# A change to a kernel

A Trainium2 kernel in raw Bass. Each change is traced through the code before it is run; then its result is given, and at the end why.

## The inputs

The reference program's inputs, by name, type and shape:

~~~text
x: float32 [3125, 256]
src: int32 [53125]
dst: int32 [53125]
edge_weight: float32 [53125]
L0_gnn_W: float32 [256, 256]
L0_gnn_bias: float32 [256]
L0_ffn_W_gat: float32 [256, 16]
L0_ffn_att_src: float32 [4, 4]
L0_ffn_att_dst: float32 [4, 4]
L0_ffn_b_gat: float32 [16]
L0_ffn_ln_gamma: float32 [16]
L0_ffn_ln_beta: float32 [16]
L0_ffn_W1: float32 [4, 256, 512]
L0_ffn_b1: float32 [4, 512]
L0_ffn_W2: float32 [4, 512, 256]
L0_ffn_b2: float32 [4, 256]
L0_ffn_edge_index: int32 [2, 32768]
~~~

## The kernel

This version passes the check below. Parts that the changes do not touch are left out, as marked.

~~~python
import concourse.bass as bass
from concourse import mybir
from contextlib import ExitStack
P = 128
class Steps:
    def __init__(self, engine, sem):
        self.engine, self.sem, self.value, self.offset = engine, sem, 0, 0
    def mark(self, instruction):
        self.value += 1
        instruction.then_inc(self.sem, 1)
    def wait(self):
        self.engine.wait_ge(self.sem, self.value + self.offset)
    def wait_but_last(self):
        self.engine.wait_ge(self.sem, self.value + self.offset - 1)
    def done(self, instruction):
        self.mark(instruction)
        self.wait()
    def enter(self, index, per_turn):
        self.begun, self.per_turn, self.offset = self.value, per_turn, index * per_turn
    def leave(self, turns):
        assert self.value == self.begun + self.per_turn, self.value - self.begun
        self.value, self.offset = self.begun + turns * self.per_turn, 0
def gnn_moe_kernel(nc, x, src, dst, edge_weight, W, bias, W_gat, att_src, att_dst, b_gat,
                   ln_gamma, ln_beta, W1, b1, W2, b2, edge_index, out):
    F32, I32, F16, BF16 = mybir.dt.float32, mybir.dt.int32, mybir.dt.float16, mybir.dt.bfloat16
    ALU, ACT, AX = mybir.AluOpType, mybir.ActivationFunctionType, mybir.AxisListType.X
    ds = bass.ds
    N, D = x.shape
    KD = D // P
    NT = -(-N // P)
    N_LAST = N - (NT - 1) * P
    NP_ = NT * P
    E1 = src.shape[0]
    G = 26
    NG = -(-E1 // (P * G))
    C1 = NG * G
    C1_FULL = E1 // P
    E1_TAIL = E1 - P * C1_FULL
    PARTS = 6
    PAIRS = G // 2
    U = 8
    DU = 3
    K1 = -(-((P * C1 + (P - 1) * NT) // P) // U) * U
    L = -(-(P * G + 2 * (P - 1) * NT) // P // 2) * 2
    EX, _, HID = W1.shape
    KH = HID // P
    HEADS = att_src.shape[0]
    CH = HEADS * EX
    ROW = CH + 2 * HEADS
    E2 = edge_index.shape[1]
    C2E = E2 // P
    C2 = NT + C2E
# ... lines 53 to 67 left out
    T5 = 5
# ... lines 69 to 71 left out
    LN_EPS = 1e-5
# ... lines 73 to 81 left out
    with ctx:
        def sb(name, shape, dt=F32):
            return ctx.enter_context(nc.sbuf_tensor(name, shape, dt))
        def sem(name):
            return ctx.enter_context(nc.semaphore(name))
        h_dram = nc.dram_tensor("h_rows", [NP_, D], F32, kind="Internal").ap()
# ... lines 88 to 91 left out
        xs = sb("xs", [P, NT, D])
        big_t = sb("big_t", [P, KD * NP_])
        big_w = sb("big_w", [P, 2 * EX * KD * HID])
        big_h = sb("big_h", [P, 2 * KH * BLK])
        big_g = sb("big_g", [P, max(C2G * ROW, (C2T + 1) * NT)])
# ... lines 97 to 99 left out
        def part(place, start, shape, dt=F32):
            n = 1
            for s in shape:
                n *= s
            words = n if dt in (F32, I32) else -(-n // 2)
            assert start + words <= place.shape[1], (place.shape, start, shape)
            v = place[:, start:start + words]
            if dt is not F32:
                v = v.bitcast(dt)
            if len(shape) == 2:
                v = v.rearrange("p (a b) -> p a b", b=shape[1])
            elif len(shape) == 3:
# ... lines 112 to 120 stand in the diff
        rsel, n_ = part(big_t, n_, [U2, NT])
        same, n_ = part(big_t, n_, [U2, P], F16)
        ocol, n_ = part(big_t, 0, [U2, C2], F16)
        olane2, n_ = part(big_t, n_, [U2, P], F16)
        oval2, n_ = part(big_t, n_, [U2, P], F16)
        W1_sb, n_ = part(big_w, 0, [KD, EX, HID])
        W2_sb, _ = part(big_w, n_, [EX, KH, D])
        cum1, _ = part(big_w, 0, [NT, C1], F16)
        OH, n_ = part(big_w, 0, [C2T, NT], BF16)
        CT, n_ = part(big_w, n_, [C2T, NT], BF16)
        TK = C2T // 3
        key_rows, _ = part(big_w, n_, [3, 2 * P], F16)
        key_rows = key_rows.rearrange("p b (v e) -> p b v e", v=2)[0:TK, :, :, :]
# ... lines 134 to 136 left out
        GT, _ = part(big_g, 0, [C2G, ROW])
        ochunk, n_ = part(big_g, 0, [PAIRS, L * 2], BF16)
        pay_sides = [part(place, start, [PARTS, PAIRS * L * 2], BF16)[0] for place, start in ((big_g, n_), (big_t, 0))]
        def pay_hot(side, c):
            v = pay_sides[side].rearrange("p v (h l e) -> p v h l e", l=L, e=2)
            return v[:, :, c // 2, :, c % 2]
        PT, _ = part(big_g, 0, [C2T + 1, NT])
        wt1, n_ = part(big_g, 3 * NT * NG, [C1])
        rest1, n_ = part(big_g, n_, [C1])
        loc1, n_ = part(big_g, n_, [C1], I32)
        low1, n_ = part(big_g, n_, [C1], I32)
        high1, n_ = part(big_g, n_, [C1], I32)
        y_sb, _ = part(big_y, 0, [2, TB * D])
        y_sb = y_sb.rearrange("p s (t d) -> p s t d", d=D)
        h_out, _ = part(big_y, 0, [T5, D])
        olT = (olT0, part(big_y, 0, [U2, P])[0])
        idx_s, n_ = part(region, 0, [K1], I32)
        w_s, n_ = part(region, n_, [K1])
        loc_s, n_ = part(region, n_, [K1])
        pack_i, n_ = part(region, n_, [K1], I32)
        n_sorting = n_
        lane1, n_ = part(region, n_, [C1], F16)
        chunk1, n_ = part(region, n_, [C1], F16)
        pay16, n_ = part(region, n_, [PARTS, C1], BF16)
        n_ranked = n_
        dst1, n_ = part(region, n_, [C1], I32)
        tile1, n_ = part(region, n_, [C1])
        n_tiled = n_
        src1, n_ = part(region, n_, [C1], I32)
        place1, n_ = part(region, n_, [C1])
        tmp1, n_ = part(region, n_, [C1], I32)
        lo2, n_ = part(region, n_ranked, [C2T])
        hi2, n_ = part(region, n_, [C2T])
        assert n_ <= n_tiled
        val2, n_ = part(region, n_, [C2T + LOOPS * U2])
        ol1, n_ = part(region, n_, [CG, P], BF16)
        pos2, n_ = part(region, n_sorting, [C2T])
        lane2, n_ = part(region, n_, [C2T + LOOPS * U2])
        col2, n_ = part(region, n_, [C2T + LOOPS * U2])
        tmp2, n_ = part(region, n_, [C2T])
        tmp2i, n_ = part(region, n_, [C2T], I32)
        SCANS = 4 * HEADS
        sums_part, _ = part(region, 0, [SCANS, C2])
        ad_e, n_ = part(region, 0, [HEADS, C2])
        e_e, n_ = part(region, n_, [HEADS, C2])
        f_e, n_ = part(region, n_, [HEADS, C2])
        s_e, n_ = part(region, n_, [HEADS, C2])
        keep, n_ = part(region, n_, [C2])
        drop_f, n_ = part(region, n_, [C2])
        drop_r, n_ = part(region, n_, [C2])
        ident = sb("ident", [P, P])
        tri = sb("tri", [P, P])
        ones = sb("ones", [P, P])
        iota16 = sb("iota16", [P, 512], F16)
        iota_k = sb("iota_k", [P, K1])
# ... lines 192 to 194 left out
        w_sb = sb("w_sb", [P, KD, D])
        wgat_sb = sb("wgat_sb", [P, KD, CH])
# ... lines 197 to 200 left out
        mv = sb("mv", [P, NT, 2])
        rstd = sb("rstd", [P, 4, NT])
        eps_c = sb("eps_c", [P, 1])
        xn = sb("xn", [P, T5, D])
        xnT = sb("xnT", [P, T5, KD, P])
        bucket = sb("bucket", [P, 6, NT])
        bucket_i = sb("bucket_i", [P, NT], I32)
# ... lines 208 to 213 stand in the diff
        stats, _ = part(rank2, 0, [NT, 6])
        tri16 = sb("tri16", [P, P], F16)
# ... lines 216 to 218 left out
        end_col = sb("end_col", [NT, 1])
        geq = part(big_y, T5 * D, [K1])[0][0:NT, :]
        tile_of_chunk = sb("tile_of_chunk", [1, K1], I32)
        big_m = sb("big_m", [P, U * (D + P)])
        msgs, n_ = part(big_m, 0, [U, D])
        S1, _ = part(big_m, n_, [U, P])
        cnt = [part(big_m, i * NT * NG, [NT, NG])[0] for i in range(6)]
        cnt_i, _ = part(big_m, 6 * NT * NG, [NT, NG], I32)
        by_g = [part(big_g, i * NT * NG, [NG, NT])[0] for i in range(3)]
        key2 = sb("key2", [P, C2], I32)
        src2 = sb("src2", [P, C2], I32)
# ... lines 230 to 237 left out
        key_tile, _ = part(starts, 0, [C2], I32)
        node_sums, n_ = part(big_m, 0, [NT, ROW])
        agg, n_ = part(big_m, n_, [NT, CH])
        agg2, n_ = part(big_m, n_, [NT, CH])
# ... lines 242 to 245 left out
        gT, n_ = part(big_g, 0, [NT, P])
        gT = gT[0:EX, :, :]
        diag, n_ = part(big_g, n_, [8, P])
        y_in = [part(place, i * EX * D, [EX, D])[0] for place, slots in ((big_h, 4), (big_w, 8), (big_t, 6)) for i in range(slots)]
# ... lines 250 to 265 stand in the diff
            table_ready table_sent gat_free
            up_mm up_free down_mm down_taken y_ready
# ... lines 268 to 270 left out
        S = {n: sem(n) for n in names}
        h_sent = [sem(f"h_sent{u}") for u in range(T5)]
# ... lines 273 to 280 left out
        def _(sp):
            sp.wait_ge(S["pads_set"], 1)
            for place, array, landed in ((src1, src, "ld_src"), (dst1, dst, "ld_dst"), (wt1, edge_weight, "ld_wt")):
# ... lines 284 to 291 stand in the diff
            for i, v in enumerate((att_src, att_dst)):
                sp.dma_start(att_b[:, i, :], v.rearrange("h e -> (h e)").unsqueeze(0).to_broadcast([P, CH])).then_inc(S["ld_w"], 16)
            for i, v in enumerate((ln_gamma, ln_beta, b_gat)):
                sp.dma_start(gam_b[:, i, :], v.unsqueeze(0).to_broadcast([P, CH])).then_inc(S["ld_w"], 16)
            with nc.allow_non_contiguous_dma(reason="2048 bias words, once"):
# ... lines 297 to 308 stand in the diff
            sp.wait_ge(S["moved_mm"], 2 + NG)
            def load_rows(k, side):
# ... lines 311 to 324 left out
            sp.dma_start(gat_dram.rearrange("(t p) r -> p t r", p=P), GT[:, 0:NT, :]).then_inc(S["table_sent"], 16)
# ... lines 326 to 343 left out
            for t in range(NT):
                sp.wait_ge(S["out_ready"], t + 1)
                rows = P if t < NT - 1 else N_LAST
                sp.dma_start(out[t * P:t * P + rows, :], xs[0:rows, t, :]).then_inc(S["out_sent"], 16)
# ... lines 348 to 351 left out
        def _(pool):
# ... lines 353 to 356 left out
            steps.wait()
            pool.nop().then_inc(S["pads_set"], 1)
# ... lines 359 to 367 left out
            steps.wait()
# ... lines 369 to 372 left out
                                          pattern=[[1, P]], channel_multiplier=-1))
            steps.mark(pool.iota(key2[:, 0:NT], pattern=[[P, NT]], base=0, channel_multiplier=1))
# ... lines 375 to 380 stand in the diff
            pool.nop().then_inc(S["consts"], 1)
# ... lines 382 to 395 stand in the diff
            steps.mark(pool.tensor_scalar(val2[:, 0:C2], src2[:, :], MIDDLE, None, ALU.subtract))
            steps.mark(pool.memset(val2[:, C2T:C2T + NT], 1.0))
            steps.wait()
            pool.wait_ge(S["edges_ready"], 1)
            for u in range(T5):
                pool.wait_ge(h_sent[u], 16 * (NT // T5))
# ... lines 402 to 407 left out
            pool.wait_ge(S["slots_free"], U + K1)
# ... lines 409 to 412 left out
            pool.dma_start(sums_dram.rearrange("(p c) r -> p (c r)", p=P), GT[:, 0:C2, :].rearrange("p c r -> p (c r)")).then_inc(S["sums_sent"], 16)
            pool.wait_ge(S["sums_sent"], 16)
# ... lines 415 to 461 stand in the diff
                act.wait_ge(S["hots_used"], g + 3)
                act.wait_ge(S["group_T_mm"], g + 1)
                nc.scalar.activation(group_sb[:, :, :], bank[3 + side][:, 0:PARTS * L].rearrange("p (v l) -> p v l", v=PARTS),
                                     ACT.Copy).then_inc(S["group_copied"], 1)
            def counts_leave(g):
                act.wait_ge(S["cnt_mm"], g + 2)
                nc.scalar.activation(CT[:, ds(g * CG, CG), :], bank[0][:, 0:CG * NT].rearrange("p (u t) -> p u t", u=CG),
                                     ACT.Copy).then_inc(S["cnt_copied"], 1)
            def group_T_leaves(g):
                act.wait_ge(S["group_T_mm"], g + 2)
                act.wait_ge(S["moved_mm"], g + 2)
                nc.scalar.activation(group_T[:, :, :], turned.rearrange("p (v l) -> p v l", v=PARTS),
                                     ACT.Copy).then_inc(S["group_T_copied"], 1)
# ... lines 475 to 478 left out
            def sort_turn(g, side, first=False):
# ... lines 480 to 486 left out
                nc.scalar.activation(ol1, ol1, ACT.Relu, scale=-2.0, bias=ones[:, 0:1]).then_inc(S["ol_ready"], 1)
# ... lines 488 to 495 left out
            act.wait_ge(S["cnt_copied"], NG + 1)
# ... lines 497 to 499 left out
            def row_hots(i, side):
# ... lines 501 to 503 left out
                nc.scalar.activation(olT[side], rows2[:, side, :, 0, :], ACT.Square, scale=-1.0, bias=iota_p[:, 0:1]).then_inc(S["olT_squares"], 1)
                act.wait_ge(S["olT_squares"], k + 1)
                nc.scalar.activation(olT[side], olT[side], ACT.Relu, scale=-2.0, bias=ones[:, 0:1]).then_inc(S["olT_ready"], 1)
            for u in range(T5):
                act.wait_ge(h_sent[u], 16 * (NT // T5))
            def dest_hots(k):
                last_u = range(DU, U)
                act.wait_ge(S["slots_free"], (k + RANK_0) * U + U)
                for u in last_u:
                    last = nc.scalar.activation(S1[:, u, :], iota16[:, 0:P], ACT.Square, scale=-1.0,
                                                bias=loc_s[:, ds((k + RANK_0) * U + u, 1)])
# ... lines 515 to 548 left out
            def hidden(tokens, e, up_before, down_before):
                act.wait_ge(S["down_mm"], 2 * TB + down_before)
                for j in range(KH):
                    act.wait_ge(S["up_mm"], up_before + (j + 1))
                    nc.scalar.activation(h_ff[:, e % 2, j, 0:tokens], bank[j][:, 0:tokens], ACT.Gelu,
                                         bias=b1_sb[:, e, j:j + 1]).then_inc(S["up_free"], 1)
            def rows(tiles, e, down_before, stored_before):
                if stored_before is not None:
                    act.wait_ge(y_stored[e % 2], stored_before)
                for t in range(tiles):
                    act.wait_ge(S["down_mm"], 2 * TB + down_before + (t + 1))
                    nc.scalar.activation(y_sb[:, e % 2, t, :], bank[4 + t][:, 0:D], ACT.Copy).then_inc(S["down_taken"], 1)
# ... lines 561 to 572 left out
            act.wait_ge(S["ld_w"], 16 * (8 + EX + 1))
# ... lines 574 to 584 left out
            nc.scalar.activation(pair[:, 1, :], pair[:, 0, :], ACT.Sqrt).then_inc(S["std_c"], 1)
# ... lines 586 to 588 left out
            for j in range(GROUPS4):
                tiles = min(4, NT - j * 4)
                act.wait_ge(S["gate_T"], j + 1)
                nc.scalar.activation(gT[:, 4 * j:4 * j + tiles, :],
                                     bank[2 + j % 2][0:EX, 0:tiles * P].rearrange("p (t n) -> p t n", n=P), ACT.Copy).then_inc(S["gate_T_copied"], 1)
                for t in range(4 * j, 4 * j + tiles):
                    if t >= 4:
                        act.wait_ge(S["gb_mm"], t - 3)
# ... lines 597 to 605 stand in the diff
                for k in range(KD):
                    last = nc.tensor.transpose(bank[u][:, k * P:(k + 1) * P], xn[:, u, k * P:(k + 1) * P], ident[:, :])
                last.then_inc(S[f"xn_T_{which}"], 1)
            def project(i, u):
                pe.wait_ge(S[f"xnT_copied_{which}"], T5 + i * T5 + (u + 1))
                pe.wait_ge(S[f"proj_taken_{which}"], i * T5 + (u + 1))
                for k in range(KD):
                    last = nc.tensor.matmul(bank[5 + u % 3][:, 0:width], xnT[:, u, k, :], rhs[:, k, :],
                                            start=(k == 0), stop=(k == KD - 1))
                last.then_inc(S[f"proj_mm_{which}"], 1)
            with pe.Fori(0, NT // T5) as i:
                for u in range(T5 + 1):
                    if u < T5:
                        transpose(i, u)
                    if u:
                        project(i, u - 1)
# ... lines 622 to 630 stand in the diff
            pe.nop().then_inc(S["group_T_mm"], 1)
            pe.nop().then_inc(S["slots_free"], U)
            pe.nop().then_inc(S["cnt_mm"], 1)
            pe.nop().then_inc(S["perm_used"], SUBS)
# ... lines 635 to 653 stand in the diff
                    last = nc.tensor.matmul(bank[3 + side][:, 0:PARTS * L], olane[:, side, c // 2, :, c % 2],
                                            pay_hot(side, c), start=(c == 0), stop=(c == G - 1))
# ... lines 656 to 669 left out
            def sort_turn(g, side, first=False, second=False):
# ... lines 671 to 675 left out
                sum_columns(g, side, range(PAIRS, G)).then_inc(S["hots_used"], 1)
                if not first:
                    move_group(g - 1, 1 - side, start=second)
                pe.wait_ge(S["tile_hots_ready"], g + 1)
# ... lines 680 to 692 left out
            def sum_chunk(turn, u, k=None, by_act=0):
                if k is None:
                    pe.wait_ge(S["onehot_ready"], turn * U + (u + 1 - by_act))
# ... lines 696 to 778 left out
            def exchange(q):
# ... lines 780 to 782 left out
                nc.tensor.transpose(bank[6][0:k, P:2 * P], edge_cols[:, 1, 0:k], ident[:, :]).then_inc(S["cols_T"], 1)
                pe.wait_ge(S["across_ready"], q + 1)
                nc.tensor.transpose(bank[7][:, 0:k], across[0:k, 2, shift:shift + P], ident[0:k, 0:k]).then_inc(S["across_T"], 1)
# ... lines 786 to 821 left out
        def _(dve):
            steps = Steps(dve, S["dve_step"])
            V = nc.vector
            dve.nop().then_inc(S["agg_free"], AGG)
# ... lines 826 to 849 stand in the diff
                    for u in range(T5):
                        t = ds(i * T5 + u, 1)
                        steps.mark(V.bn_stats(stats[:, t, :].rearrange("p a s -> p (a s)"), xs[:, t, :].rearrange("p a d -> p (a d)")))
                    steps.leave(NT // T5)
                steps.wait()
                for t in range(NT):
                    steps.mark(V.bn_aggr(mv[:, t, :], stats[:, t, :]))
                steps.wait()
                inverse_deviation(rstd, mv[:, :, 1], which)
            def apply_turn(i, which, keep_before):
                for u in range(T5):
                    t = ds(i * T5 + u, 1)
                    if keep_before:
                        keep_transposed(i - 1, u)
                    dve.wait_ge(S[f"xn_T_{which}"], i * T5 + (u + 1))
                    V.tensor_scalar(xn[:, u, :], xs[:, t, :].rearrange("p a d -> p (a d)"),
                                    mv[:, t, 0:1].rearrange("p a s -> p (a s)"), rstd[:, 3, t],
                                    ALU.subtract, ALU.mult).then_inc(S[f"xn_ready_{which}"], 1)
# ... lines 868 to 875 stand in the diff
                steps.done(V.tensor_tensor(r[:, 3, :], r[:, 2, :], r[:, 2, :], ALU.mult))
# ... lines 877 to 905 stand in the diff
            total, number, last_, end_, first_ = (bucket[:, i, :] for i in range(5))
            steps.done(V.tensor_scalar(total, cnt[1][:, :, NG - 1], float(P - 1), None, ALU.add))
# ... lines 908 to 911 left out
            dve.nop().then_inc(S["ends_ready"], 1)
# ... lines 913 to 924 left out
            for g in range(NG):
                steps.mark(V.tensor_tensor_scan(by_g[1][:, g, :], ones[:, 0:NT], by_g[0][:, g, :], 0.0, ALU.mult, ALU.add))
            steps.wait()
# ... lines 928 to 936 stand in the diff
            steps.done(V.tensor_tensor(span, by_g[1][:, :, :], span, ALU.subtract))
            steps.done(V.tensor_reduce(global_chunk[:, 0, :], span, AX, ALU.add))
            steps.done(V.tensor_tensor(span, span, cnt[4][:, :, :].rearrange("p b g -> p g b"), ALU.mult))
            steps.done(V.tensor_reduce(global_chunk[:, 1, :], span, AX, ALU.add))
            steps.done(V.tensor_scalar(global_chunk[:, 0, :], global_chunk[:, 0, :], -NO_CHUNK, NO_CHUNK, ALU.mult, ALU.add))
# ... lines 942 to 967 stand in the diff
            steps.done(V.tensor_copy(hi2[:, 0:C2], key_tile))
# ... lines 969 to 975 stand in the diff
            steps.done(V.tensor_single_scalar(tmp1, tmp1, 7, ALU.logical_shift_right))
            steps.mark(V.tensor_copy(chunk1, tmp1))
            steps.wait()
            dve.nop().then_inc(S["ranks_done"], 1)
            def hots_turn(g, side):
# ... lines 981 to 997 left out
                V.tensor_scalar(ogc[:, side, :], iota16[0:L, 0:K1], global_chunk[0:L, 2, ds(g, 1)], None,
                                ALU.is_equal).then_inc(S["ogc_ready"], 1)
                V.tensor_tensor(OH[:, ds(g * CG, CG), :], iota16[:, 0:NT].unsqueeze(1).to_broadcast([P, CG, NT]),
                                hi2[:, ds(g * CG, CG)].unsqueeze(2).to_broadcast([P, CG, NT]), ALU.is_equal).then_inc(S["tile_hots_ready"], 1)
# ... lines 1002 to 1006 left out
            dve.wait_ge(S["moved_mm"], 2 + NG)
# ... lines 1008 to 1013 left out
            def dest_hots(turn, u):
                c = ds(turn * U + u, 1)
                V.tensor_scalar(S1[:, u, :], iota_k[:, 0:P], loc_s[:, c], w_s[:, c], ALU.is_equal, ALU.mult).then_inc(S["onehot_ready"], 1)
# ... lines 1017 to 1286 left out
    args.append(nc.dram_tensor("out_rows", shape, _mybir.dt.float32, kind="ExternalOutput").ap())
    gnn_moe_kernel(nc, *args)
    return _run(nc, [arrays], core_ids=[0]).results[0]["out_rows"]
~~~

## The check

Each version is built for the chip and then run in the instruction-level simulator with its race detector on. The run must end, and the outputs must be finite and agree with the reference within bounds. A version can fail by a data race, a semaphore race, a deadlock, NaN or inf, wrong values, a read of memory that it has not written, or a refusal by the build. The simulator fills memory that was never written with NaN and refuses most reads of bytes that still belong to an earlier tile.

## Change 1, to the kernel above

~~~diff
--- before.py
+++ after.py
@@ -112,9 +112,8 @@
                 v = v.rearrange("p (a b c) -> p a b c", b=shape[1], c=shape[2])
             return v, start + words
         xT, _ = part(big_t, 0, [KD, NP_])
-        ind5, n_ = part(big_t, 0, [T5, C1])
-        at5, n_ = part(big_t, n_, [T5, C1])
-        in5, n_ = part(big_t, n_, [T5, C1])
+        ind1, n_ = part(big_t, 0, [NT, C1], F16)
+        r5, n_ = part(big_t, n_, [T5, C1], F16)
         rows2, n_ = part(big_t, 0, [2, U2, 2 * P], F16)
         rows2 = rows2.rearrange("p s u (v e) -> p s u v e", v=2)
         olT0, n_ = part(big_t, n_, [U2, P])
@@ -208,6 +207,7 @@
         global_chunk = sb("global_chunk", [P, 3, NG])
         ogc = sb("ogc", [L, 2, K1], BF16)
         ident16 = sb("ident16", [P, P], BF16)
+        ident_h = sb("ident_h", [P, P], F16)
         iota2 = sb("iota2", [P, P, 2], F16)
         keyc2 = sb("keyc2", [P, C2T])
         rank2 = sb("rank2", [P, C2T])
@@ -250,16 +250,22 @@
         YS, Y_FIRST = len(y_in), 4
         bank = [ctx.enter_context(nc.psum_tensor(f"bank{i}", [P, 512], F32)) for i in range(8)]
         AGG = 4
+        ranks_p = bank[4][:, 0:C1]
+        before_p, counts_p = (bank[b][:, 0:NT * NG] for b in (5, 6))
         turned = bank[5][0:L, 0:PARTS * P // 2].bitcast(BF16)
+        def turned_a(t):
+            return bank[t // 2 % 2][:, t % 2 * D:(t % 2 + 1) * D]
+        def projected_a(t):
+            return bank[2 + t // 2 % 2][:, t % 2 * D:(t % 2 + 1) * D]
         def agg_bank(u):
             return bank[(0, 1, 4, 5)[u % AGG]][:, 0:D]
         names = """ld_src ld_dst ld_wt ld_x ld_w ld_keys ld_ffw pads_set consts dve_step pool_step
-            counts_ready counts_mm ends_ready ends_mm geq_ready geq_mm
-            var_a std_a xn_ready_a xn_T_a xnT_copied_a proj_mm_a proj_taken_a
+            counts_ready counts_mm ends_ready ends_mm geq_ready geq_mm rank_rows rank_mm
+            sums_a squares_a scale_a var_a std_a xn_ready_a xn_T_a xnT_copied_a proj_mm_a proj_taken_a
             var_b std_b xn_ready_b xn_T_b xnT_copied_b proj_mm_b proj_taken_b xT_done
             hots_ready hots_used group_copied group_T_mm group_T_copied ogc_ready moved_mm
             edges_ready onehot_ready slots_free act_squares act_relu act_onehot_ready agg_free
-            in_ready place_added bias_added ranks_done keys_ready tile_hots_ready
+            bias_added ranks_done keys_ready tile_hots_ready
             squares_ready ol_ready cnt_mm cnt_copied tot2_ready base2_mm places_ready
             keys_T keys_T_copied key_rows_sent olT_squares olT_ready ranked r_mm r_used
             lanes_ready lane_squares lane_hots perm_ready perm_scaled perm_used perm_mm perm_taken
@@ -284,8 +290,8 @@
                 sp.dma_start(place[:, 0:C1_FULL], array[0:P * C1_FULL].rearrange("(p c) -> p c", c=C1_FULL)).then_inc(S[landed], 16)
                 with nc.allow_non_contiguous_dma(reason="the last few edges, one to a partition"):
                     sp.dma_start(place[0:E1_TAIL, C1_FULL:C1], array[P * C1_FULL:E1].rearrange("(p c) -> p c", c=1)).then_inc(S[landed], 16)
-            sp.dma_start(xs[:, 0:NT - 1, :], x[0:(NT - 1) * P, :].rearrange("(t p) d -> p t d", p=P)).then_inc(S["ld_x"], 16)
-            sp.dma_start(xs[0:N_LAST, NT - 1, :], x[(NT - 1) * P:N, :]).then_inc(S["ld_x"], 16)
+            sp.dma_start(key2[:, NT:C2], edge_index[1, :].rearrange("(p c) -> p c", c=C2E)).then_inc(S["ld_keys"], 16)
+            sp.dma_start(src2[:, NT:C2], edge_index[0, :].rearrange("(p c) -> p c", c=C2E)).then_inc(S["ld_keys"], 16)
             sp.dma_start(w_sb[:, :, :], W.rearrange("(k p) n -> p k n", p=P)).then_inc(S["ld_w"], 16)
             sp.dma_start(wgat_sb[:, :, :], W_gat.rearrange("(k p) n -> p k n", p=P)).then_inc(S["ld_w"], 16)
             sp.dma_start(bias_b[:, :], bias.unsqueeze(0).to_broadcast([P, D])).then_inc(S["ld_w"], 16)
@@ -297,12 +303,9 @@
                 for e in range(EX):
                     sp.dma_start(b1_sb[:, e, :], b1[e, :].rearrange("(j p) -> p j", p=P)).then_inc(S["ld_w"], 16)
             sp.dma_start(b2_sb[:, :], b2).then_inc(S["ld_w"], 16)
-            sp.dma_start(key2[:, NT:C2], edge_index[1, :].rearrange("(p c) -> p c", c=C2E)).then_inc(S["ld_keys"], 16)
-            sp.dma_start(src2[:, NT:C2], edge_index[0, :].rearrange("(p c) -> p c", c=C2E)).then_inc(S["ld_keys"], 16)
-            with sp.Fori(0, NT // T5) as i:
-                for u in range(T5):
-                    sp.wait_ge(S["proj_taken_a"], 2 + i * T5 + (u + 1))
-                    sp.dma_start(h_dram[ds((i * T5 + u) * P, P), :], h_out[:, u, :]).then_inc(h_sent[u], 16)
+            for t in range(NT):
+                sp.wait_ge(S["proj_taken_a"], t + 1)
+                sp.dma_start(h_dram[t * P:(t + 1) * P, :], h_out[:, t % T5, :]).then_inc(h_sent[t % T5], 16)
             sp.wait_ge(S["keys_T_copied"], 6)
             sp.dma_start(rows_dram.rearrange("(b c) v e -> c b v e", b=3), key_rows[:, :, :, :]).then_inc(S["key_rows_sent"], 16)
             sp.wait_ge(S["key_rows_sent"], 16)
@@ -375,6 +378,7 @@
             steps.mark(pool.iota(src2[:, 0:NT], pattern=[[P, NT]], base=0, channel_multiplier=1))
             steps.wait()
             steps.mark(pool.tensor_copy(ident16[:, :], ident[:, :]))
+            steps.mark(pool.tensor_copy(ident_h[:, :], ident[:, :]))
             steps.done(pool.memset(tri16[:, :], 1.0))
             steps.done(pool.affine_select(out=tri16[:, :], in_=tri16[:, :], compare_op=ALU.is_gt, fill=0.0, base=0,
                                           pattern=[[-1, P]], channel_multiplier=1))
@@ -382,14 +386,6 @@
             pool.wait_ge(S["xn_ready_a"], NT)
             pool.wait_ge(S["ld_w"], 16 * (8 + EX + 1))
             pool.tensor_tensor(xs[:, :, :], xs[:, :, :], bias_b[:, :].unsqueeze(1).to_broadcast([P, NT, D]), ALU.add).then_inc(S["bias_added"], 1)
-            steps.done(pool.memset(place1, 0.0))
-            pool.nop().then_inc(S["place_added"], T5)
-            with pool.Fori(0, NT // T5) as i:
-                for u in range(T5):
-                    pool.wait_ge(S["in_ready"], 1 + i * T5 + (u + 1))
-                    pool.wait_ge(S["place_added"], T5 + i * T5 + u)
-                    pool.nop(nofuse=True)
-                    pool.tensor_tensor(place1, place1, in5[:, u, :], ALU.add).then_inc(S["place_added"], 1)
             pool.wait_ge(S["ranks_done"], 1)
             pool.wait_ge(S["ld_keys"], 32)
             steps.done(pool.memset(val2, 0.0))
@@ -415,47 +411,79 @@
             for t in range(NT):
                 pool.indirect_dma_start(node_sums[:, t, :], None, sums_dram,
                                         bass.IndirectOffsetOnAxis(ap=endpos[:, t:t + 1], axis=0)).then_inc(sums_in, 16)
+        def ln_a_act(act):
+            act.wait_ge(S["ld_x"], 32)
+            for t in range(NT):
+                if t >= T5:
+                    act.wait_ge(S["sums_a"], t - T5 + 1)
+                nc.scalar.activation(xn[:, t % T5, :], xs[:, t, :], ACT.Copy, accum_out=mv[:, t, 0:1]).then_inc(S["sums_a"], 1)
+            act.wait_ge(S["sums_a"], NT)
+            nc.scalar.activation(bucket[:, 5, :], mv[:, :, 0], ACT.Copy, scale=-1.0 / D).then_inc(S["sums_a"], 1)
+            act.wait_ge(S["sums_a"], NT + 1)
+            for t in range(NT):
+                if t >= T5:
+                    act.wait_ge(S["squares_a"], t - T5 + 1)
+                nc.scalar.activation(xn[:, t % T5, :], xs[:, t, :], ACT.Square, bias=bucket[:, 5, t:t + 1], accum_out=mv[:, t, 1:2]
+                                     ).then_inc(S["squares_a"], 1)
+            act.wait_ge(S["var_a"], 1)
+            nc.scalar.activation(rstd[:, 1, :], rstd[:, 0, :], ACT.Sqrt).then_inc(S["std_a"], 1)
+            def apply(t):
+                if t >= T5:
+                    act.wait_ge(S["xn_T_a"], t - T5 + 1)
+                nc.scalar.activation(xn[:, t % T5, :], xs[:, t, :], ACT.Identity, scale=rstd[:, 3, t:t + 1],
+                                     bias=mv[:, t, 0:1]).then_inc(S["xn_ready_a"], 1)
+            def copy(t):
+                act.wait_ge(S["xn_T_a"], t + 1)
+                if t >= T5:
+                    act.wait_ge(S["proj_mm_a"], t - T5 + 1)
+                nc.scalar.activation(xnT[:, t % T5, :, :], turned_a(t).rearrange("p (k n) -> p k n", k=KD), ACT.Copy
+                                     ).then_inc(S["xnT_copied_a"], 1)
+            def take(t):
+                act.wait_ge(S["proj_mm_a"], t + 1)
+                if t >= T5:
+                    act.wait_ge(h_sent[t % T5], t // T5 * 16)
+                nc.scalar.activation(h_out[:, t % T5, :], projected_a(t), ACT.Copy).then_inc(S["proj_taken_a"], 1)
+            act.wait_ge(S["scale_a"], 1)
+            for t in range(NT + 2):
+                if t < NT:
+                    apply(t)
+                if 0 < t <= NT:
+                    copy(t - 1)
+                if t > 1:
+                    take(t - 2)
         def ln_act(act, which):
-            out_rows = (lambda i, u: h_out[:, u, :]) if which == "a" else (lambda i, u: GT[:, ds(i * T5 + u, 1), 0:CH])
+            out_rows = lambda i, u: GT[:, ds(i * T5 + u, 1), 0:CH]
             def copy(i, u):
                 act.wait_ge(S[f"xn_T_{which}"], T5 + i * T5 + (u + 1))
                 act.wait_ge(S[f"proj_mm_{which}"], i * T5 + (u + 1))
-                if which == "b":
-                    act.wait_ge(S["xT_done"], i * T5 + (u + 1))
+                act.wait_ge(S["xT_done"], i * T5 + (u + 1))
                 view = bank[u][:, 0:D].rearrange("p (k n) -> p k n", k=KD)
                 nc.scalar.activation(xnT[:, u, :, :], view, ACT.Copy).then_inc(S[f"xnT_copied_{which}"], 1)
-            def take(i, u, first):
+            def take(i, u):
                 act.wait_ge(S[f"proj_mm_{which}"], T5 + i * T5 + (u + 1))
-                if which == "a" and not first:
-                    act.wait_ge(h_sent[u], i * 16)
-                width = D if which == "a" else CH
-                nc.scalar.activation(out_rows(i, u), bank[5 + u % 3][:, 0:width], ACT.Copy).then_inc(S[f"proj_taken_{which}"], 1)
-            def turn(i, first=False):
+                nc.scalar.activation(out_rows(i, u), bank[5 + u % 3][:, 0:CH], ACT.Copy).then_inc(S[f"proj_taken_{which}"], 1)
+            with act.Fori(0, NT // T5) as i:
                 for u in range(T5 + 1):
                     if u < T5:
                         copy(i, u)
                     if u:
-                        take(i, u - 1, first)
-            turn(0, True)
-            with act.Fori(1, NT // T5) as i:
-                turn(i)
+                        take(i, u - 1)
         @block.scalar
         def _(act):
-            act.nop().then_inc(S["xnT_copied_a"], T5)
+            act.wait_ge(S["pads_set"], 1)
+            act.dma_start(xs[:, 0:NT - 1, :], x[0:(NT - 1) * P, :].rearrange("(t p) d -> p t d", p=P)).then_inc(S["ld_x"], 16)
+            act.dma_start(xs[0:N_LAST, NT - 1, :], x[(NT - 1) * P:N, :]).then_inc(S["ld_x"], 16)
             act.nop().then_inc(S["xnT_copied_b"], T5)
-            act.nop().then_inc(S["proj_taken_a"], 2)
             act.nop().then_inc(S["proj_taken_b"], 2)
             act.nop().then_inc(S["group_copied"], 2)
             act.nop().then_inc(S["cnt_copied"], 1)
             act.nop().then_inc(S["perm_scaled"], 1)
             act.nop().then_inc(S["up_free"], KH)
             act.nop().then_inc(S["down_taken"], TB)
-            act.wait_ge(S["var_a"], 1)
-            nc.scalar.activation(rstd[:, 1, :], rstd[:, 0, :], ACT.Sqrt).then_inc(S["std_a"], 1)
-            ln_act(act, "a")
+            ln_a_act(act)
             for n in range(6):
                 act.wait_ge(S["keys_T"], n + 1)
-                nc.scalar.activation(key_rows[:, n // 2, n % 2, :], bank[n][0:TK, 0:P], ACT.Copy).then_inc(S["keys_T_copied"], 1)
+                nc.scalar.activation(key_rows[:, n // 2, n % 2, :], bank[n // 2][0:TK, n % 2 * P:(n % 2 + 1) * P], ACT.Copy).then_inc(S["keys_T_copied"], 1)
             act.wait_ge(S["keys_ready"], 1)
             act.wait_ge(S["ranks_done"], 1)
             def group_leaves(g, side):
@@ -597,9 +625,29 @@
                     for e in range(2):
                         last = nc.scalar.activation(diag[:, t % 4 * 2 + e, :], ident[:, :], ACT.Copy, scale=gate[:, EX - 2 + e, t:t + 1])
                     last.then_inc(S["diag_ready"], 1)
+        def ln_a_pe(pe):
+            def transpose(t):
+                pe.wait_ge(S["xn_ready_a"], t + 1)
+                if t >= 4:
+                    pe.wait_ge(S["xnT_copied_a"], t - 3)
+                for k in range(KD):
+                    last = nc.tensor.transpose(turned_a(t)[:, k * P:(k + 1) * P], xn[:, t % T5, k * P:(k + 1) * P], ident[:, :])
+                last.then_inc(S["xn_T_a"], 1)
+            def project(t):
+                pe.wait_ge(S["xnT_copied_a"], t + 1)
+                if t >= 4:
+                    pe.wait_ge(S["proj_taken_a"], t - 3)
+                for k in range(KD):
+                    last = nc.tensor.matmul(projected_a(t), xnT[:, t % T5, k, :], w_sb[:, k, :], start=(k == 0), stop=(k == KD - 1))
+                last.then_inc(S["proj_mm_a"], 1)
+            for t in range(NT + 1):
+                if t < NT:
+                    transpose(t)
+                if t:
+                    project(t - 1)
+            pe.wait_ge(S["proj_taken_a"], NT)
         def ln_pe(pe, which):
-            rhs = w_sb if which == "a" else wgat_sb
-            width = D if which == "a" else CH
+            rhs, width = wgat_sb, CH
             def transpose(i, u):
                 pe.wait_ge(S[f"xn_ready_{which}"], i * T5 + (u + 1))
                 pe.wait_ge(S[f"xnT_copied_{which}"], i * T5 + (u + 1))
@@ -622,9 +670,7 @@
             pe.wait_ge(S[f"proj_taken_{which}"], 2 + NT)
         @block.tensor
         def _(pe):
-            pe.nop().then_inc(S["xn_T_a"], T5)
             pe.nop().then_inc(S["xn_T_b"], T5)
-            pe.nop().then_inc(S["proj_mm_a"], T5)
             pe.nop().then_inc(S["proj_mm_b"], T5)
             pe.nop().then_inc(S["hots_used"], 2)
             pe.nop().then_inc(S["moved_mm"], 2)
@@ -635,19 +681,23 @@
             pe.nop().then_inc(S["r_mm"], 2)
             pe.nop().then_inc(S["down_mm"], 2 * TB)
             pe.wait_ge(S["consts"], 1)
-            pe.wait_ge(S["ld_w"], 16 * (8 + EX + 1))
-            ln_pe(pe, "a")
+            for b in range(NT):
+                pe.wait_ge(S["rank_rows"], b + 1)
+                nc.tensor.matmul(ranks_p, ident_h[:, :], r5[:, b % T5, :], start=(b == 0), stop=(b == NT - 1)).then_inc(S["rank_mm"], 1)
             pe.wait_ge(S["counts_ready"], 1)
             flat = cnt[0][:, :, :].rearrange("p b g -> p (b g)")
-            nc.tensor.matmul(bank[0][:, 0:NT * NG], tri[:, :], flat, start=True, stop=True)
-            nc.tensor.matmul(bank[1][:, 0:NT * NG], ones[:, :], flat, start=True, stop=True).then_inc(S["counts_mm"], 1)
+            nc.tensor.matmul(before_p, tri[:, :], flat, start=True, stop=True)
+            nc.tensor.matmul(counts_p, ones[:, :], flat, start=True, stop=True).then_inc(S["counts_mm"], 1)
             pe.wait_ge(S["ends_ready"], 1)
-            nc.tensor.matmul(bank[2][0:NT, 0:1], bucket[0:1, 3, :], ones[0:1, 0:1], start=True, stop=True).then_inc(S["ends_mm"], 1)
+            nc.tensor.matmul(bank[7][0:NT, K1:K1 + 1], bucket[0:1, 3, :], ones[0:1, 0:1], start=True, stop=True).then_inc(S["ends_mm"], 1)
+            pe.wait_ge(S["ld_w"], 16 * (8 + EX + 1))
+            ln_a_pe(pe)
             pe.wait_ge(S["geq_ready"], 1)
-            nc.tensor.matmul(bank[3][0:1, 0:K1], ones[0:NT, 0:1], geq, start=True, stop=True).then_inc(S["geq_mm"], 1)
+            nc.tensor.matmul(bank[7][0:1, 0:K1], ones[0:NT, 0:1], geq, start=True, stop=True).then_inc(S["geq_mm"], 1)
             pe.wait_ge(S["keys_ready"], 1)
             for n in range(6):
-                nc.tensor.transpose(bank[n][0:TK, 0:P], (lo2, keyc2)[n % 2][:, n // 2 * TK:(n // 2 + 1) * TK], ident[:, :]).then_inc(S["keys_T"], 1)
+                nc.tensor.transpose(bank[n // 2][0:TK, n % 2 * P:(n % 2 + 1) * P],
+                                    (lo2, keyc2)[n % 2][:, n // 2 * TK:(n // 2 + 1) * TK], ident[:, :]).then_inc(S["keys_T"], 1)
             pe.wait_ge(S["keys_T_copied"], 6)
             def sum_columns(g, side, columns):
                 for c in columns:
@@ -826,24 +876,13 @@
             dve.nop().then_inc(S["r_used"], 2)
             dve.nop().then_inc(S["gat_free"], SLOTS)
             dve.nop().then_inc(S["xT_done"], T5)
-            dve.nop().then_inc(S["in_ready"], 1)
             dve.nop().then_inc(S["hots_ready"], 1)
             dve.wait_ge(S["consts"], 1)
             dve.wait_ge(S["ld_src"], 32)
             dve.wait_ge(S["ld_dst"], 32)
             dve.wait_ge(S["ld_wt"], 32)
-            steps.mark(V.tensor_single_scalar(tmp1, src1, 7, ALU.logical_shift_right))
-            steps.mark(V.tensor_single_scalar(loc1, src1, P - 1, ALU.bitwise_and))
-            steps.mark(V.tensor_single_scalar(low1, dst1, 0xFF, ALU.bitwise_and))
-            steps.mark(V.tensor_single_scalar(high1, dst1, 0xF00, ALU.bitwise_and))
-            steps.done(V.tensor_copy(pay16[:, 0, :], wt1))
-            steps.mark(V.tensor_copy(tile1, tmp1))
-            steps.mark(V.tensor_copy(pay16[:, 3, :], loc1))
-            steps.mark(V.tensor_scalar(pay16[:, 4, :], low1, float(P), None, ALU.mult))
-            steps.mark(V.tensor_scalar(pay16[:, 5, :], high1, float(P), None, ALU.mult))
-            steps.done(V.tensor_tensor(rest1, wt1, pay16[:, 0, :], ALU.subtract))
-            steps.done(V.tensor_copy(pay16[:, 1, :], rest1))
-            steps.done(V.tensor_tensor(pay16[:, 2, :], rest1, pay16[:, 1, :], ALU.subtract))
+            steps.done(V.tensor_single_scalar(tmp1, src1, 7, ALU.logical_shift_right))
+            steps.done(V.tensor_copy(tile1, tmp1))
             def statistics(which):
                 with dve.Fori(0, NT // T5) as i:
                     steps.enter(i, T5)
@@ -868,8 +907,8 @@
             def keep_transposed(i, u):
                 dve.wait_ge(S["xnT_copied_b"], T5 + i * T5 + (u + 1))
                 V.tensor_copy(xT[:, :, ds((i * T5 + u) * P, P)], xnT[:, u, :, :]).then_inc(S["xT_done"], 1)
-            def inverse_deviation(r, variance, which):
-                steps.done(V.tensor_scalar(r[:, 0, :], variance, LN_EPS, None, ALU.add))
+            def inverse_deviation(r, variance, which, over=1.0):
+                steps.done(V.tensor_scalar(r[:, 0, :], variance, 1.0 / over, LN_EPS, ALU.mult, ALU.add))
                 dve.nop().then_inc(S[f"var_{which}"], 1)
                 dve.wait_ge(S[f"std_{which}"], 1)
                 steps.done(V.reciprocal(r[:, 2, :], r[:, 1, :]))
@@ -877,29 +916,36 @@
                 steps.done(V.tensor_tensor(r[:, 3, :], r[:, 3, :], r[:, 0, :], ALU.mult))
                 steps.done(V.tensor_scalar(r[:, 3, :], r[:, 3, :], -0.5, 1.5, ALU.mult, ALU.add))
                 steps.done(V.tensor_tensor(r[:, 3, :], r[:, 3, :], r[:, 2, :], ALU.mult))
-            dve.wait_ge(S["ld_keys"], 32)
-            steps.done(V.tensor_single_scalar(key_tile, key2[:, :], 7, ALU.logical_shift_right))
-            steps.done(V.tensor_single_scalar(key2[:, :], key2[:, :], P - 1, ALU.bitwise_and))
-            dve.wait_ge(S["ld_x"], 32)
-            statistics("a")
-            with dve.Fori(0, NT // T5) as i:
-                steps.enter(i, 2 * T5)
-                for u in range(T5):
-                    steps.mark(V.tensor_scalar(ind5[:, u, :], tile1, iota_k[:, ds(i * T5 + u, 1)], None, ALU.is_equal))
-                apply_turn(i, "a", False)
+            def indicate(b):
+                steps.mark(V.tensor_scalar(ind1[:, b, :], tile1, iota_k[:, b:b + 1], None, ALU.is_equal))
+            def count(b):
+                steps.mark(V.tensor_tensor_scan(cum1[:, b, :], ones[:, 0:1].to_broadcast([P, C1]), ind1[:, b, :], 0.0, ALU.mult, ALU.add))
+            def rank_row(b):
+                if b >= T5:
+                    dve.wait_ge(S["rank_mm"], b - T5 + 1)
+                V.tensor_tensor(r5[:, b % T5, :], ind1[:, b, :], cum1[:, b, :], ALU.mult).then_inc(S["rank_rows"], 1)
+            for first in range(0, NT, T5):
+                for b in range(first, first + T5):
+                    indicate(b)
                 steps.wait()
-                for u in range(T5):
-                    steps.mark(V.tensor_tensor_scan(cum1[:, ds(i * T5 + u, 1), :].rearrange("p a c -> p (a c)"),
-                                                    ones[:, 0:1].to_broadcast([P, C1]), ind5[:, u, :], 0.0, ALU.mult, ALU.add))
-                steps.wait()
-                steps.leave(NT // T5)
+                for b in range(first - T5, first):
+                    if b >= 0:
+                        rank_row(b)
+                for b in range(first, first + T5):
+                    count(b)
+            steps.wait()
             ends = cum1.rearrange("p b (g c) -> p b g c", c=G)[:, :, :, G - 1]
             steps.mark(V.tensor_copy(cnt[0][:, :, 0:1], ends[:, :, 0:1]))
             steps.done(V.tensor_tensor(cnt[0][:, :, 1:NG], ends[:, :, 1:NG], ends[:, :, 0:NG - 1], ALU.subtract))
             dve.nop().then_inc(S["counts_ready"], 1)
+            for b in range(NT - T5, NT):
+                rank_row(b)
+            dve.wait_ge(S["squares_a"], NT)
+            inverse_deviation(rstd, mv[:, :, 1], "a", over=D)
+            V.tensor_tensor(mv[:, :, 0], bucket[:, 5, :], rstd[:, 3, :], ALU.mult).then_inc(S["scale_a"], 1)
             dve.wait_ge(S["counts_mm"], 1)
             flat = [c[:, :, :].rearrange("p b g -> p (b g)") for c in cnt]
-            steps.mark(V.tensor_copy(flat[5], bank[1][:, 0:NT * NG]))
+            steps.mark(V.tensor_copy(flat[5], counts_p))
             steps.wait()
             steps.done(V.tensor_tensor_scan(flat[1], first_g[:, :, :].rearrange("p b g -> p (b g)"), flat[5],
                                             0.0, ALU.mult, ALU.add))
@@ -928,9 +974,10 @@
             steps.done(V.tensor_tensor(by_g[0][:, :, :], by_g[1][:, :, :], by_g[0][:, :, :], ALU.subtract))
             steps.done(V.tensor_tensor(cnt[4][:, :, :], by_g[0][:, :, :].rearrange("p g b -> p b g"), cnt[3][:, :, :], ALU.subtract))
             steps.done(V.scalar_tensor_tensor(flat[5], flat[4], float(P), flat[2], ALU.mult, ALU.add))
-            steps.done(V.tensor_tensor(flat[5], flat[5], bank[0][:, 0:NT * NG], ALU.add))
-            steps.done(V.tensor_scalar(flat[5], flat[5], 1.0, None, ALU.subtract))
-            steps.done(V.tensor_tensor(cnt[5][:, :, 1:NG], cnt[5][:, :, 1:NG], ends[:, :, 0:NG - 1], ALU.subtract))
+            steps.done(V.tensor_tensor(flat[5], flat[5], before_p, ALU.add))
+            offsets = counts_p.rearrange("p (b g) -> p b g", b=NT)
+            steps.done(V.tensor_scalar(counts_p, flat[5], 1.0, None, ALU.subtract))
+            steps.done(V.tensor_tensor(offsets[:, :, 1:NG], offsets[:, :, 1:NG], ends[:, :, 0:NG - 1], ALU.subtract))
             span = by_g[2][:, :, :]
             steps.done(V.tensor_scalar(span, by_g[1][:, :, :], iota_p[:, 0:1], None, ALU.is_le))
             steps.done(V.tensor_scalar(by_g[1][:, :, :], by_g[0][:, :, :], iota_p[:, 0:1], None, ALU.is_le))
@@ -942,26 +989,17 @@
             steps.done(V.tensor_tensor(global_chunk[:, 0, :], global_chunk[:, 0, :], global_chunk[:, 1, :], ALU.subtract))
             steps.done(V.tensor_scalar(global_chunk[:, 2, :], global_chunk[:, 0, :], iota_p[:, 0:1], None, ALU.add))
             dve.wait_ge(S["ends_mm"], 1)
-            steps.done(V.tensor_copy(end_col[:, :], bank[2][0:NT, 0:1]))
+            steps.done(V.tensor_copy(end_col[:, :], bank[7][0:NT, K1:K1 + 1]))
             V.tensor_scalar(geq, iota_k[0:NT, :], end_col[:, 0:1], None, ALU.is_ge).then_inc(S["geq_ready"], 1)
-            dve.wait_ge(S["geq_mm"], 1)
-            steps.done(V.tensor_scalar(tile_of_chunk[:, :], bank[3][0:1, 0:K1], float(NT - 1), None, ALU.min))
-            with dve.Fori(0, NT // T5) as i:
-                steps.enter(i, T5)
-                dve.wait_ge(S["in_ready"], i * T5 + 1)
-                for u in range(T5):
-                    b = ds(i * T5 + u, 1)
-                    steps.mark(V.tensor_tensor(at5[:, u, :].rearrange("p (g c) -> p g c", c=G),
-                                               cum1[:, b, :].rearrange("p a (g c) -> p (a g) c", c=G),
-                                               cnt[5][:, b, :].rearrange("p a g -> p (a g)").unsqueeze(2).to_broadcast([P, NG, G]),
-                                               ALU.add))
-                steps.wait()
-                for u in range(T5):
-                    dve.wait_ge(S["place_added"], i * T5 + (u + 1))
-                    V.scalar_tensor_tensor(in5[:, u, :], tile1, iota_k[:, ds(i * T5 + u, 1)], at5[:, u, :],
-                                           ALU.is_equal, ALU.mult).then_inc(S["in_ready"], 1)
-                steps.leave(NT // T5)
-            dve.wait_ge(S["in_ready"], 1 + NT)
+            for b in range(NT):
+                steps.mark(V.copy_predicated(place1.rearrange("p (g c) -> p g c", c=G),
+                                             ind1[:, b, :].bitcast(mybir.dt.uint16).rearrange("p (g c) -> p g c", c=G),
+                                             offsets[:, b, :].unsqueeze(2).to_broadcast([P, NG, G])))
+            dve.wait_ge(S["ld_keys"], 32)
+            steps.done(V.tensor_single_scalar(key_tile, key2[:, :], 7, ALU.logical_shift_right))
+            steps.done(V.tensor_single_scalar(key2[:, :], key2[:, :], P - 1, ALU.bitwise_and))
+            dve.wait_ge(S["rank_mm"], NT)
+            steps.done(V.tensor_tensor(place1, place1, ranks_p, ALU.add))
             for v, pad in ((lo2, -1.0), (hi2, -1.0), (keyc2[:, :], 0.0)):
                 steps.mark(V.memset(v[:, C2:C2T], pad))
             steps.mark(V.tensor_copy(lo2[:, 0:C2], key2[:, :]))
@@ -969,7 +1007,18 @@
             steps.done(V.tensor_scalar(keyc2[:, 0:C2], hi2[:, 0:C2], float(P), MIDDLE, ALU.mult, ALU.subtract))
             steps.done(V.tensor_tensor(keyc2[:, 0:C2], keyc2[:, 0:C2], lo2[:, 0:C2], ALU.add))
             dve.nop().then_inc(S["keys_ready"], 1)
-            dve.wait_ge(S["place_added"], T5 + NT)
+            dve.wait_ge(S["geq_mm"], 1)
+            steps.done(V.tensor_scalar(tile_of_chunk[:, :], bank[7][0:1, 0:K1], float(NT - 1), None, ALU.min))
+            steps.mark(V.tensor_single_scalar(loc1, src1, P - 1, ALU.bitwise_and))
+            steps.mark(V.tensor_single_scalar(low1, dst1, 0xFF, ALU.bitwise_and))
+            steps.mark(V.tensor_single_scalar(high1, dst1, 0xF00, ALU.bitwise_and))
+            steps.done(V.tensor_copy(pay16[:, 0, :], wt1))
+            steps.mark(V.tensor_copy(pay16[:, 3, :], loc1))
+            steps.mark(V.tensor_scalar(pay16[:, 4, :], low1, float(P), None, ALU.mult))
+            steps.mark(V.tensor_scalar(pay16[:, 5, :], high1, float(P), None, ALU.mult))
+            steps.done(V.tensor_tensor(rest1, wt1, pay16[:, 0, :], ALU.subtract))
+            steps.done(V.tensor_copy(pay16[:, 1, :], rest1))
+            steps.done(V.tensor_tensor(pay16[:, 2, :], rest1, pay16[:, 1, :], ALU.subtract))
             steps.done(V.tensor_copy(tmp1, place1))
             steps.done(V.tensor_single_scalar(src1, tmp1, P - 1, ALU.bitwise_and))
             steps.mark(V.tensor_copy(lane1, src1))
~~~

### Trace

1. Hunks in order.
 - `ind5/at5/in5` become `ind1` [NT,C1] and `r5` [T5,C1], F16, in big_t.
 - `ident_h` is added.
 - PSUM names: `ranks_p` is bank 4, `before_p` and `counts_p` are banks 5 and 6; `turned_a` takes halves of banks 0-1, `projected_a` halves of banks 2-3. New semaphores are `rank_rows rank_mm sums_a squares_a scale_a`; `in_ready place_added` go.
 - SP loads keys early; the x loads move to the ACT queue; h stores are unrolled.
 - Pool builds `ident_h` and loses the `place1` memset and add loop.
 - ACT gains `ln_a_act`; key transposes are packed two to a bank.
 - PE gains rank matmuls and `ln_a_pe`; ends and geq go to bank 7.
 - DVE gets a new ranking, `copy_predicated` into `place1`, and payload splitting moved after `keys_ready`.

2. Space. `ind1` takes NT*C1/2 words and `r5` T5*C1/2, against 15*C1 before. `turned_a` needs 2*D <= 512, and `part` asserts its own extents. The new SBUF tensor `ident_h` is 256 bytes per partition, small growth.

3. Is `ident_h` written before its read? Pool marks `pool.tensor_copy(ident_h[:, :], ident[:, :])`, and the following `steps.done` waits before `consts`; PE waits on `consts`. Closed by that wait.

4. Rank ring. DVE writes r5[b % 5] and increments `rank_rows`; PE waits for b+1 and increments `rank_mm`. At b=0..4 no wait is needed; at b=5 DVE waits `rank_mm` >= 1, the reader of slot 0; at b=NT-1 it waits for NT-5. `rank_row` for the first group runs after the second group's `steps.wait()`, so its counts have finished; the last group follows an explicit wait. F16 ranks up to C1 <= 512 are exact. This ring holds.

5. Statistics. `sums_a` reaches NT, then ACT writes `bucket[:, 5, :]`, then NT+1 is awaited. Squares count to NT, DVE waits for that, applies 1/D and LN_EPS, hands `var_a` to ACT and receives `std_a`. `scale_a` follows the write of the negated mean times rstd, and `apply` waits for it. xn slots: `apply(5)` waits `xn_T_a` >= 1. No cycle appears: `transpose(4)` needs copy 0, which ACT issues before `apply(4)`.

6. h stores. SP waits `proj_taken_a` >= t+1; `take(5)` waits h_sent[0] >= 16, and `take(NT-1)` waits (NT-1)//5*16. Each semaphore ends at 16*(NT/5), matching the later `16 * (NT // T5)`. Consistent.

7. Can ACT read one half of a bank while PE writes the other? `transpose(1)` waits only `xn_ready_a` >= 2, while `copy(0)` reads bank 0 once `xn_T_a` >= 1. Both use bank 0, at columns 0:D and D:2D, and nothing orders them. The Trainium skill (PSUM) says that two engines on one bank and quadrant collide even on disjoint columns. The packed key transposes have the same shape. This is a possible race finding, depending on overlap and on whether the detector works by bank rather than by byte; it stays open.

8. `copy_predicated`. The mask 1.0 in F16 is 0x3C00 as uint16, nonzero; the data in `offsets` is one PSUM input; `place1` is F32. The twenty-odd calls are marked without a wait between them and write the same range; each edge position is selected by its own tile only. The initial memset is gone, so every position must belong to some tile below NT; the pad value of `src1` is on left-out lines. The Vector queue is in-order, but whether the detector accepts these unawaited writes is not settled here.

9. Bank 7. `end_col` is read from column K1 and completes before `geq_ready`; the geq matmul comes after that. `tile_of_chunk` waits `geq_mm`. Ordered.

10. The moved payload lines. Do `dst1` and `src1` still hold edges when read? The layout lines give `n_ranked = n_`, then `dst1, n_ = part(region, n_, [C1], I32)` and `tile1`. Further down, `lo2, n_ = part(region, n_ranked, [C2T])`, then `hi2`, with `assert n_ <= n_tiled`. So `lo2` starts on the first word of `dst1`, and `lo2` plus `hi2` lie over `dst1` and `tile1`. The diff does not alter these lines.

11. Order before the change: `low1` and `high1` were taken from `dst1` at the start of the DVE block, long before `V.tensor_copy(lo2[:, 0:C2], key2[:, :])`. After the change DVE first runs `V.memset(v[:, C2:C2T], pad)`, the copies into `lo2` and `hi2`, and `keys_ready`. Only later does it run `steps.mark(V.tensor_single_scalar(low1, dst1, 0xFF, ALU.bitwise_and))` and its 0xF00 partner. No reload of `dst1` stands between them.

12. Values. `lo2` holds F32 forms of integers 0..127. Their nonzero mantissa bits are high, so the low 12 bits of each word are zero: `low1` and `high1` become 0 there. The -1.0 pads also give 0. `pay16[:, 4, :]` and `pay16[:, 5, :]` then carry destination 0 for every overwritten edge column. `src1` starts at n_tiled, beyond the overlay, so `loc1` survives; `wt1` lies in big_g, after the three by_g tables.

13. Are these accesses a race instead? They share the DVE, and the `steps.done` waits between them order everything; the bytes are initialised and finite, so neither a race nor an uninitialised read arises from this. The carried node index is in range at 0, so the aggregation simply uses wrong rows.

14. Weighing. The overwritten `dst1` is certain on every schedule and yields finite, widely wrong sums. The shared banks of step 7 and the unawaited predicated writes of step 8 could be reported earlier as a race, but both rest on the detector's granularity. The forecast is wrong values, with a race as the second possibility.

Verdict before the run: it gives wrong values (chance of passing: 4 in 100).

### Result

The version failed with a data race.

~~~text
PsumBankConflict: PSUM bank conflict (core 0): Activation READ(bank0) and the earlier PE WRITE(bank0) both use PSUM bank 0, partitions 0-31, and nothing orders them: the earlier instruction is PE instruction #32 and engine Activation is only synchronized with PE instructions through #30.
Prior Instruction I-5133 :  PE Matmult out=[dt.float32@bank0_set+384:[[512, 128], [1, 128]]] in=[dt.float32@ident_set:[[128, 128], [1, 128]], dt.float32@xn_set+384:[[1280, 128], [1, 128]]] start_tensor_calc=True stop_tensor_calc=True is_transpose=True tile_size=(128, 128) tile_position=(0, 0)  update:S[xn_T_a]++1
Current Instruction I-3434 : ACT Activation wait:S[xn_T_a]>=1 out=[dt.float32@xnT_set:[[1280, 128], [1, 256]]] in=[dt.float32@bank0_set:[[512, 128], [1, 256]], 0, 1, 0] func=ActivationFunctionType.Copy  update:S[xnT_copied_a]++1
~~~

## Trying a fix

Step 7: I-5133, PE #32, is transpose(1) writing `bank0_set+384`; I-3434 is copy(0), synchronized through #30. Give each tile a whole bank, likewise `projected_a` and the key transposes. Steps 10 to 12: read `dst1` before `lo2` overwrites it.

~~~diff
--- before.py
+++ after.py
@@ -255,7 +255,7 @@
         turned = bank[5][0:L, 0:PARTS * P // 2].bitcast(BF16)
         def turned_a(t):
-            return bank[t // 2 % 2][:, t % 2 * D:(t % 2 + 1) * D]
+            return bank[t % 2][:, 0:D]
         def projected_a(t):
-            return bank[2 + t // 2 % 2][:, t % 2 * D:(t % 2 + 1) * D]
+            return bank[2 + t % 2][:, 0:D]
         def agg_bank(u):
             return bank[(0, 1, 4, 5)[u % AGG]][:, 0:D]
@@ -484,5 +484,5 @@
             for n in range(6):
                 act.wait_ge(S["keys_T"], n + 1)
-                nc.scalar.activation(key_rows[:, n // 2, n % 2, :], bank[n // 2][0:TK, n % 2 * P:(n % 2 + 1) * P], ACT.Copy).then_inc(S["keys_T_copied"], 1)
+                nc.scalar.activation(key_rows[:, n // 2, n % 2, :], bank[n][0:TK, 0:P], ACT.Copy).then_inc(S["keys_T_copied"], 1)
             act.wait_ge(S["keys_ready"], 1)
             act.wait_ge(S["ranks_done"], 1)
@@ -629,6 +629,6 @@
             def transpose(t):
                 pe.wait_ge(S["xn_ready_a"], t + 1)
-                if t >= 4:
-                    pe.wait_ge(S["xnT_copied_a"], t - 3)
+                if t >= 2:
+                    pe.wait_ge(S["xnT_copied_a"], t - 1)
                 for k in range(KD):
                     last = nc.tensor.transpose(turned_a(t)[:, k * P:(k + 1) * P], xn[:, t % T5, k * P:(k + 1) * P], ident[:, :])
@@ -636,6 +636,6 @@
             def project(t):
                 pe.wait_ge(S["xnT_copied_a"], t + 1)
-                if t >= 4:
-                    pe.wait_ge(S["proj_taken_a"], t - 3)
+                if t >= 2:
+                    pe.wait_ge(S["proj_taken_a"], t - 1)
                 for k in range(KD):
                     last = nc.tensor.matmul(projected_a(t), xnT[:, t % T5, k, :], w_sb[:, k, :], start=(k == 0), stop=(k == KD - 1))
@@ -697,5 +697,5 @@
             pe.wait_ge(S["keys_ready"], 1)
             for n in range(6):
-                nc.tensor.transpose(bank[n // 2][0:TK, n % 2 * P:(n % 2 + 1) * P],
+                nc.tensor.transpose(bank[n][0:TK, 0:P],
                                     (lo2, keyc2)[n % 2][:, n // 2 * TK:(n // 2 + 1) * TK], ident[:, :]).then_inc(S["keys_T"], 1)
             pe.wait_ge(S["keys_T_copied"], 6)
@@ -999,4 +999,6 @@
             steps.done(V.tensor_single_scalar(key_tile, key2[:, :], 7, ALU.logical_shift_right))
             steps.done(V.tensor_single_scalar(key2[:, :], key2[:, :], P - 1, ALU.bitwise_and))
+            steps.mark(V.tensor_single_scalar(low1, dst1, 0xFF, ALU.bitwise_and))
+            steps.mark(V.tensor_single_scalar(high1, dst1, 0xF00, ALU.bitwise_and))
             dve.wait_ge(S["rank_mm"], NT)
             steps.done(V.tensor_tensor(place1, place1, ranks_p, ALU.add))
@@ -1011,6 +1013,4 @@
             steps.done(V.tensor_scalar(tile_of_chunk[:, :], bank[7][0:1, 0:K1], float(NT - 1), None, ALU.min))
             steps.mark(V.tensor_single_scalar(loc1, src1, P - 1, ALU.bitwise_and))
-            steps.mark(V.tensor_single_scalar(low1, dst1, 0xFF, ALU.bitwise_and))
-            steps.mark(V.tensor_single_scalar(high1, dst1, 0xF00, ALU.bitwise_and))
             steps.done(V.tensor_copy(pay16[:, 0, :], wt1))
             steps.mark(V.tensor_copy(pay16[:, 3, :], loc1))
~~~

Each ring is now two whole banks, and PE waits `t - 1`, so copy or take t-2 precedes reuse. ACT issues those in turns before the ones PE then needs, so no cycle forms. Key transposes use banks 4 and 5 only after `keys_ready`, when their DVE readers have finished. The `place1` add's `steps.done` covers the moved reads. The unawaited `copy_predicated` writes, and places that no tile selects, remain the main risk. Chance of passing: 66 in 100.

The patched version failed with a data race.

~~~text
RaceCondition: Single-core race (core 0)
WRITE(region) without proper synchronization with prior op WRITE(region) which is DVE instruction #138, but this WRITE is only synchronized with DVE instructions through #136.
Prior Instruction I-7522 : DVE CopyPredicated out=[dt.float32@region_set+4672:[[5504, 128], [1, 416]]] in=[dt.uint16@big_t_set:[[12800, 128], [1, 416]], dt.float32@bank6_set:[[512, 128], [1, 16], [0, 26]]]  update:S[dve_step]++1
Current Instruction I-7523 : DVE CopyPredicated out=[dt.float32@region_set+4672:[[5504, 128], [1, 416]]] in=[dt.uint16@big_t_set+416:[[12800, 128], [1, 416]], dt.float32@bank6_set+16:[[512, 128], [1, 16], [0, 26]]]  update:S[dve_step]++1
~~~

### A second try, on top of the first

The bank conflict is gone and a second fault, the one step 8 left open, now shows. I-7522 is DVE #138, the `copy_predicated` of b=0: its mask starts at `big_t_set` and its data at `bank6_set`. I-7523 is b=1, with mask offset 416 and data offset 16. Both write the same 416 columns at `region_set+4672`, which is `place1`. The change's `for b in range(NT)` loop only marks each call, so the later write is synchronized only through #136; the #137 between them is the `geq` write. Disjoint masks do not help, since the detector takes the whole output as written, and queue order is not accepted as completion. Each call has to finish before the next one starts, so `steps.mark` becomes `steps.done`. The other `steps.mark` writes that the change adds go to separate slices or arrays.

~~~diff
--- before.py
+++ after.py
@@ -993,5 +993,5 @@
             V.tensor_scalar(geq, iota_k[0:NT, :], end_col[:, 0:1], None, ALU.is_ge).then_inc(S["geq_ready"], 1)
             for b in range(NT):
-                steps.mark(V.copy_predicated(place1.rearrange("p (g c) -> p g c", c=G),
+                steps.done(V.copy_predicated(place1.rearrange("p (g c) -> p g c", c=G),
                                              ind1[:, b, :].bitcast(mybir.dt.uint16).rearrange("p (g c) -> p g c", c=G),
                                              offsets[:, b, :].unsqueeze(2).to_broadcast([P, NG, G])))
~~~

Each predicated write is now awaited through `dve_step`, so the b=1 write is ordered after #138, and so on to the last tile. The step count is unchanged and every awaited increment comes from an instruction already issued, so no deadlock arises. What remains is a `place1` position that no tile selects, which would keep old or NaN bytes now that the memset is gone, or a hidden conflict in left-out lines that use banks 6 and 7 later. Chance of passing: 75 in 100.

The patched version passed the check.

The passing run confirms the three groups of edits together: whole banks, the early read of `dst1`, and `steps.done` around `copy_predicated`. Of these edits, the second run bears out only that the first conflict was gone. That every position of `place1` is selected by some tile rests on pad values in left-out lines; the passing run found no position unset. No run tested the key transposes or the `dst1` move alone, and the patched version was not run on a chip. The patch cures the conflicts. It gives up the half-bank packing, so each ring has two turns instead of four, and each predicated write waits for the previous one.

## Why change 1 failed

The rule for the first fault is in the Trainium skill (PSUM) as well as in the message: a TensorE write and a ScalarE read on one bank and quadrant collide even at disjoint columns, and colliding reads mostly return wrong data. A chip would be harmed whenever the two overlap in time. Before the change `bank[u]` gave each transpose of a turn its own bank, and the six key transposes used `bank[n]`.

The second fault falls under the check's rule for overlapping writes: between two Vector instructions too, a later write to the same range needs a wait that covers the earlier one's completion, or an explicit drain, and the mask does not shrink the range that counts as written. Before the change `place1` was built by Pool adds, each behind a wait on `place_added`. Each position is selected by its own tile only. If a predicated write leaves the other positions untouched, the final values do not depend on these waits, so this part of the patch may do no more than satisfy the check. No run shows that the values would have differed without the waits.

The trace in hindsight. Step 7 found the exact pair, `transpose(1)` against `copy(0)`, and correctly said that nothing orders them. Step 14 then demoted it because it would "rest on the detector's granularity". That was a doubt where step 7 had already cited the rule by bank and quadrant, and the check counts a bank conflict as a data race. Step 14 put the unawaited writes of step 8 under the same doubt, and the second run reported those as a race too.

Step 14 ranked the overwritten `dst1` first as certain, although it noted itself that the other two could be reported earlier. The transposes run in the first LayerNorm, while DVE takes `low1` from `dst1` only after `geq_mm`, which PE raises after `ln_a_pe`, so the bank conflict is met first.

The fault of steps 10 to 12 is sound by the printed layout: `lo2` begins on `dst1`. No run showed it: the first run ended at the bank conflict, the first try already moved `low1` and `high1` ahead of the writes to `lo2`, and the patched version keeps that order.

To carry over. When a change packs two turns of a ring into column halves of one PSUM bank, check that each engine's accesses to one half are ordered against any other engine's accesses to the other half in the same quadrant, because the Trainium skill's rule goes by bank and quadrant, not by column.
